# A change to a kernel

A Trainium2 kernel in raw Bass. Each change is traced through the code before it is run; then its result is given, and at the end why.

## The inputs

The reference program's inputs, by name, type and shape:

~~~text
x: float32 [8, 112, 256]
ctx_1024: float32 [8, 375, 256]
mask_SxS2_ik0: int32 [112, 375]
L0_attn_w_qkv: float32 [256, 768]
L0_attn_b_qkv: float32 [768]
L0_attn_w_out: float32 [256, 256]
L0_attn_b_out: float32 [256]
L0_xattn_Wq: float32 [256, 256]
L0_xattn_Wk: float32 [256, 256]
L0_xattn_Wv: float32 [256, 256]
L0_ffn_W1: float32 [1024, 256]
L0_ffn_b1: float32 [1024]
L0_ffn_W2: float32 [256, 1024]
L0_ffn_b2: float32 [256]
~~~

## The kernel

This version passes the check below. Parts that the changes do not touch are left out, as marked.

~~~python
from contextlib import ExitStack
import concourse.bass as bass
from concourse import mybir
ALU = mybir.AluOpType
ACT = mybir.ActivationFunctionType
AX = mybir.AxisListType
F32 = mybir.dt.float32
F32R = mybir.dt.float32r
BF16 = mybir.dt.bfloat16
I32 = mybir.dt.int32
B, S, D = 8, 112, 256
T = B * S
P = 128
KD = D // P
NH, DH = 16, 16
S2 = 375
CC, CP = 3, 125
F = 1024
FB = F // P
TC = 512
HALVES = 2
HB = B // HALVES
HT = HB * S
NG, GH = 4, 4
QUAD = 32
MAGIC = 0x5F3759DF
STRIDE, WINDOW = 32, 64
EPS = 1e-5
BIG = -1.0e30
PARTS = 3
QK = 6 * DH
QKM = QK + 2
Q_RUNS = [(0, 0, 3), (3, 0, 2), (5, 0, 1)]
K_RUNS = [(b, p, 1) for b, p in enumerate((0, 0, 0, 1, 1, 2))]
def build(nc, x, ctx_rows, ctx_cols, mask, w_qkv, b_qk, b_v, w_out, b_out, wq, wk, wv_t,
          w1_t, b1, w2_t, b2, eye, eye_b, k_ones, band, band_t, out):
    with ExitStack() as stack:
        def sb(name, shape, dt=F32, where=stack):
            return where.enter_context(nc.sbuf_tensor(name, shape, dt))
        def bank(name):
            return stack.enter_context(nc.psum_tensor(name, [P, 512], F32))
        def sem(name):
            return stack.enter_context(nc.semaphore(name))
# ... lines 44 to 48 left out
        bqk_s = sb("bqk_s", [P, 4])
        bv_s = sb("bv_s", [S, D])
        bout_s = sb("bout_s", [S, D])
        b1_s = sb("b1_s", [P, FB])
        b2_s = sb("b2_s", [S, D])
        eye_s = sb("eye_s", [P, P])
        eyeb_s = sb("eyeb_s", [P, P], BF16)
        band_s = sb("band_s", [S, S], BF16)
        bandt_s = sb("bandt_s", [S, S], BF16)
        ones_s = sb("ones_s", [P, P])
        mask_i = sb("mask_i", [S, S2], I32)
        mask_s = sb("mask_s", [S, S2])
        x_s = sb("x_s", [S, B, D])
        x1_s = sb("x1_s", [S, B, D])
        xn_s = sb("xn_s", [S, B, D])
# ... lines 64 to 67 left out
        tmp = sb("tmp", [S, 2, B])
        v_s = sb("v_s", [S, B, NH, DH + 1])
        nmax = sb("nmax", [S, NH])
        shift = sb("shift", [NH, 2, S], BF16)
        pt_s = sb("pt_s", [S, 2, GH, S])
        ov_s = sb("ov_s", [P, NG, S])
        rec_s = sb("rec_s", [S, NH])
        o_s = sb("o_s", [S, D])
        ot_s = sb("ot_s", [P, KD, S])
        xr_s = sb("xr_s", [S, D])
        xt_s = sb("xt_s", [P, KD, S])
        tt_s = sb("tt_s", [P, KD, S])
        sc_s = sb("sc_s", [S, S2])
        p2_s = sb("p2_s", [S, S2])
        red_s = sb("red_s", [S, 2])
        rec2_s = sb("rec2_s", [S, 2])
        p2t_s = sb("p2t_s", [CP, CC, S])
        y_s = sb("y_s", [S, D])
        yt_s = sb("yt_s", [P, KD, S])
        w1_s = sb("w1_s", [P, KD, F])
        w2_s = sb("w2_s", [P, FB, D])
        w1_r = sb("w1_r", [P, KD, F], F32R)
        w2_r = sb("w2_r", [P, FB, D], F32R)
        wsum = sb("wsum", [P, 2, 2])
        thr = sb("thr", [P, 2, 3])
        low_s = sb("low_s", [P, 2, TC])
        with ExitStack() as first:
            wqkv_s = sb("wqkv_s", [P, KD, 3 * D], F32, first)
            xn_t = sb("xn_t", [P, KD, T], F32, first)
            part_s = sb("part_s", [P, 2, PARTS, HT], BF16, first)
            rest_s = sb("rest_s", [P, 2, HT], F32, first)
        ctx_r = sb("ctx_r", [CP, B * CC, D])
        with ExitStack() as early:
            q_st = sb("q_st", [QKM, NH, T], BF16, early)
            k_st = sb("k_st", [QKM, NH, T], BF16, early)
            ctx_t = sb("ctx_t", [P, KD, B * S2], F32, early)
        xh_t = sb("xh_t", [P, KD, T], F32R)
        xl_t = sb("xl_t", [P, KD, T], F32R)
        h_s = sb("h_s", [P, 2, HT])
        hh_s = sb("hh_s", [P, FB, T], F32R)
        hl_s = sb("hl_s", [P, FB, T], F32R)
        parts_d = nc.dram_tensor("parts_d", (2, PARTS, P, 2, T), BF16, kind="Internal").ap()
        banks = [bank(f"bank{i}") for i in range(8)]
        def sems(names):
            return [sem(n) for n in names.split()]
        ld_eye, ld_x0, ld_x1, ld_qk, ld_v, ld_c, ld_wx, ld_ctx = sems(
            "ld_eye ld_x0 ld_x1 ld_qk ld_v ld_c ld_wx ld_ctx")
        ld_x = [ld_x0, ld_x1]
        ld_w = sems("ld_w1 ld_w2")
        ones_ok, vones_ok, kones_ok, mask_ok, ovz_ok = sems("ones_ok vones_ok kones_ok mask_ok ovz_ok")
        st_ok, mv_ok, var_ok, root_ok, xn_ok = sems("st_ok mv_ok var_ok root_ok xn_ok")
        xnp_ok, xnt_ok, qkp_ok, p1_ok, r1_ok, p2_ok, p3_ok, vp_ok, v_ok, xb_ok = sems(
            "xnp_ok xnt_ok qkp_ok p1_ok r1_ok p2_ok p3_ok vp_ok v_ok xb_ok")
        pw_ok = sems("pw_ok0 pw_ok1")
        qk_ld = sems("qk_ld0 qk_ld1")
        wa_p, wa_ok, ws_ok, wsp_ok, thr_sum, thr_ok, low_ok, tern_ok = sems(
            "wa_p wa_ok ws_ok wsp_ok thr_sum thr_ok low_ok tern_ok")
        s_ok, max_ok, mt_ok, sh_ok, sl_ok, shift_ld = sems("s_ok max_ok mt_ok sh_ok sl_ok shift_ld")
        st_p, exp_ok, pv_ok, ov_ok, op_ok, rec_ok, o_ok, otp_ok, ot_ok, ao_ok, x1_ok = sems(
            "st_p exp_ok pv_ok ov_ok op_ok rec_ok o_ok otp_ok ot_ok ao_ok x1_ok")
        xr_ok, xtp_ok, xt_ok, ttp_ok, tt_ok, s2_ok, sc_ok, nm2_ok, e2_ok, r2_ok = sems(
            "xr_ok xtp_ok xt_ok ttp_ok tt_ok s2_ok sc_ok nm2_ok e2_ok r2_ok")
        ptp_ok, pt_ok, yp_ok, y_ok, ytp_ok, yt_ok, co_ok, x2_ok = sems(
            "ptp_ok pt_ok yp_ok y_ok ytp_ok yt_ok co_ok x2_ok")
        x3p_ok, x3h_ok, x3l_ok, hp_ok, h_ok, hh_ok, hl_ok, f_ok, y2_ok, xb2_ok, st_out = sems(
            "x3p_ok x3h_ok x3l_ok hp_ok h_ok hh_ok hl_ok f_ok y2_ok xb2_ok st_out")
        def after(eng, signal, count):
            if count > 0:
                eng.wait_ge(signal, count)
        V0, OV, OP, SMALL, AO = 4, 4, 5, 6, 7
        XT, TT, SC, PT, YY, YT, CO = 0, 1, 2, 3, 4, 5, 6
        HID = (2, 7)
        OUT = (3, 4, 5, 6)
        block = stack.enter_context(nc.Block())
        @block.sync
        def _(sp):
            for h in range(HALVES):
                sp.dma_start(x_s[:, HB * h:HB * h + HB, :],
                             x[HB * h:HB * h + HB].rearrange("b s d -> s b d")).then_inc(ld_x[h], 16)
                if h == 0:
                    sp.dma_start(wqkv_s[:, :, 0:2 * D],
                                 w_qkv[:, 0:2 * D].rearrange("(k p) e -> p k e", p=P)).then_inc(ld_qk, 16)
                    sp.dma_start(bqk_s[:], b_qk).then_inc(ld_qk, 16)
            sp.dma_start(wqkv_s[:, :, 2 * D:3 * D],
                         w_qkv[:, 2 * D:3 * D].rearrange("(k p) e -> p k e", p=P)).then_inc(ld_v, 16)
            sp.dma_start(bv_s[:], b_v.partition_broadcast(S)).then_inc(ld_v, 16)
            for w, src in ((wq_s, wq), (wk_s, wk), (wvt_s, wv_t), (wout_s, w_out)):
                sp.dma_start(w[:], src.rearrange("(k p) e -> p k e", p=P)).then_inc(ld_wx, 16)
            for h in range(HALVES):
                for m in range(4):
                    n = 4 * h + m
                    sp.wait_ge(p3_ok, n + 1)
                    sp.dma_start(parts_d[m // 2, :, :, m % 2, HT * h:HT * h + HT].rearrange("c p t -> p c t"),
                                 part_s[:, n % 2]).then_inc(pw_ok[n % 2], 16)
                    if m % 2:
                        side = m // 2
                        for p in range(2):
                            sp.wait_ge(pw_ok[p], 16 * (2 * h + side + 1))
                        dst, runs = ((q_st, Q_RUNS), (k_st, K_RUNS))[side]
                        for row, part, count in runs:
                            sp.dma_start(
                                dst[DH * row:DH * (row + count), :, HT * h:HT * h + HT],
                                parts_d[side, part:part + count, :, :, HT * h:HT * h + HT].rearrange(
                                    "c (d g) k t -> (c d) (g k) t", d=DH)).then_inc(qk_ld[h], 16)
            for b in range(B):
                sp.wait_ge(sl_ok, b + 1)
                for r in range(2):
                    sp.dma_start(q_st[QK + r:QK + r + 1, :, S * b:S * b + S],
                                 shift[:, r, :]).then_inc(shift_ld, 16)
            for b in range(B):
                sp.wait_ge(y2_ok, b + 1)
                sp.dma_start(out[b], x_s[:, b, :]).then_inc(st_out, 16)
            sp.wait_ge(st_out, 16 * B)
        @block.gpsimd
        def _(pool):
            pool.dma_start(eye_s[:], eye).then_inc(ld_eye, 16)
            for dst, src in ((eyeb_s, eye_b), (band_s, band), (bandt_s, band_t), (mask_i, mask),
                             (bout_s, b_out.partition_broadcast(S)), (b2_s, b2.partition_broadcast(S)), (b1_s, b1)):
                pool.dma_start(dst[:], src).then_inc(ld_c, 16)
            pool.memset(ones_s[:], 1.0).then_inc(ones_ok, 1)
            pool.memset(v_s[:, :, :, DH:DH + 1], 1.0).then_inc(vones_ok, 1)
            pool.dma_start(k_st[QK:QKM].rearrange("p h t -> p (h t)"), k_ones).then_inc(kones_ok, 16)
            pool.wait_ge(qk_ld[0], 16 * (len(Q_RUNS) + len(K_RUNS)))
            pool.dma_start(w1_s[:], w1_t.rearrange("(k p) f -> p k f", p=P)).then_inc(ld_w[0], 16)
            pool.wait_ge(qk_ld[1], 16 * (len(Q_RUNS) + len(K_RUNS)))
            pool.dma_start(w2_s[:], w2_t.rearrange("(k p) d -> p k d", p=P)).then_inc(ld_w[1], 16)
            for k in range(KD):
                pool.dma_start(ctx_t[:, k, :], ctx_cols[P * k:P * k + P, :]).then_inc(ld_ctx, 16)
            pool.wait_ge(qkp_ok, 8)
            pool.wait_ge(vp_ok, B)
            for p in range(2):
                pool.wait_ge(pw_ok[p], 16 * 4)
            pool.wait_ge(p3_ok, 8)
            for h in range(HALVES):
                n = B * CC // HALVES
                pool.dma_start(ctx_r[:, n * h:n * h + n, :],
                               ctx_rows.rearrange("(c p) d -> p c d", p=CP)[:, n * h:n * h + n, :]).then_inc(ld_ctx, 16)
            pool.wait_ge(ld_c, 16 * 7)
            pool.wait_ge(xn_ok, B)
            for b in range(B):
                pool.tensor_tensor(x_s[:, b, :], x_s[:, b, :], bout_s[:], ALU.add).then_inc(xb_ok, 1)
            pool.wait_ge(thr_ok, 4)
            for i, (w, t) in enumerate(((w1_s, w1_r), (w2_s, w2_r))):
                wf = w[:].rearrange("p a b -> p (a b)")
                tf = t[:].rearrange("p a b -> p (a b)")
                for c in range(KD * F // TC):
                    n = KD * F // TC * i + c
                    sl = slice(TC * c, TC * c + TC)
                    after(pool, tern_ok, n - 1)
                    pool.tensor_scalar(low_s[:, c % 2, :], wf[:, sl], thr[:, i, 2:3], None, ALU.is_lt).then_inc(low_ok, 1)
                    pool.tensor_scalar(wf[:, sl], wf[:, sl], thr[:, i, 1:2], None, ALU.is_gt).then_inc(low_ok, 1)
                    pool.wait_ge(low_ok, 2 * n + 2)
                    pool.tensor_tensor(tf[:, sl], wf[:, sl], low_s[:, c % 2, :], ALU.subtract).then_inc(tern_ok, 1)
            for b in range(B):
                pool.wait_ge(x2_ok, b + 1)
                pool.tensor_tensor(x_s[:, b, :], x1_s[:, b, :], b2_s[:], ALU.add).then_inc(xb2_ok, 1)
        @block.scalar
        def _(act):
            def wide(n):
                return banks[n][:, 0:KD * S].rearrange("p (k s) -> p k s", k=KD)
            act.wait_ge(ld_qk, 32)
            for h in range(HALVES):
                for k in range(KD):
                    act.wait_ge(xnp_ok, KD * h + k + 1)
                    act.copy(xn_t[:, k, HT * h:HT * h + HT], banks[k][:, 0:HT]).then_inc(xnt_ok, 1)
                for m in range(4):
                    n = 4 * h + m
                    act.wait_ge(qkp_ok, n + 1)
                    after(act, pw_ok[n % 2], 16 * (n // 2))
                    act.activation(part_s[:, n % 2, 0, :], banks[2 + n % 2][:, 0:HT], ACT.Identity,
                                   bias=bqk_s[:, m:m + 1]).then_inc(p1_ok, 1)
                    act.wait_ge(r1_ok, n + 1)
                    act.copy(part_s[:, n % 2, 1, :], rest_s[:, n % 2, :]).then_inc(p2_ok, 1)
            for k in range(KD):
                act.wait_ge(wa_p, k + 1)
                act.copy(wa_s[:, k, :], banks[6 + k][:, 0:D]).then_inc(wa_ok, 1)
            def shift_high(b):
                act.wait_ge(mt_ok, b + 1)
                after(act, shift_ld, 32 * b)
                act.copy(shift[:, 0, :], banks[SMALL][0:NH, 0:S]).then_inc(sh_ok, 1)
            def values_out(b):
                act.wait_ge(pv_ok, NG * b + NG)
                after(act, op_ok, b)
                act.copy(ov_s[:], banks[OV][:, 0:NG * S].rearrange("p (g s) -> p g s", g=NG)).then_inc(ov_ok, 1)
            def probs(b, g):
                n = NG * b + g
                act.wait_ge(st_p, n + 1)
                after(act, pv_ok, n - 1)
                act.activation(pt_s[:, g % 2, :, :],
                               banks[2 + g % 2][0:S, 0:GH * S].rearrange("p (h s) -> p h s", h=GH),
                               ACT.Exp, scale=DH ** -0.5).then_inc(exp_ok, 1)
            def heads_out(b):
                act.wait_ge(otp_ok, b + 1)
                after(act, ao_ok, b)
                act.copy(ot_s[:], wide(SMALL)).then_inc(ot_ok, 1)
            def a_slot(b):
                if 0 <= b - 1 < B:
                    shift_high(b - 1)
                if 0 <= b - 3 < B:
                    values_out(b - 3)
                if 0 <= b - 2 < B:
                    probs(b - 2, 0)
                    probs(b - 2, 1)
                if 0 <= b - 3 < B:
                    heads_out(b - 3)
                if 0 <= b - 2 < B:
                    probs(b - 2, 2)
                    probs(b - 2, 3)
            def norm_out(b):
                act.wait_ge(xtp_ok, b + 1)
                after(act, ttp_ok, b)
                act.copy(xt_s[:], wide(XT)).then_inc(xt_ok, 1)
            def query_out(b):
                act.wait_ge(ttp_ok, b + 1)
                after(act, s2_ok, b)
                act.copy(tt_s[:], wide(TT)).then_inc(tt_ok, 1)
            def x_slot(b):
                if 0 <= b - 1 < B:
                    act.wait_ge(ptp_ok, b)
                    after(act, yp_ok, b - 1)
                    act.copy(p2t_s[:], banks[PT][0:CP, 0:CC * S].rearrange("p (c s) -> p c s", c=CC)).then_inc(pt_ok, 1)
                if b + 1 < B:
                    norm_out(b + 1)
# ... lines 291 to 304 left out
                if 0 <= b - 1 < B:
                    act.wait_ge(ytp_ok, b)
                    after(act, co_ok, b - 1)
                    act.copy(yt_s[:], wide(YT)).then_inc(yt_ok, 1)
            def ffn_in(h):
                for k in range(KD):
                    act.wait_ge(x3p_ok, KD * h + k + 1)
                    act.copy(xh_t[:, k, HT * h:HT * h + HT], banks[k][:, 0:HT]).then_inc(x3h_ok, 1)
            def ffn_hidden(h, f):
                n = FB * h + f
                act.wait_ge(hp_ok, n + 1)
                after(act, hl_ok, n - 1)
                act.activation(h_s[:, n % 2, :], banks[HID[n % 2]][:, 0:HT], ACT.Gelu,
                               bias=b1_s[:, f:f + 1]).then_inc(h_ok, 1)
            for b in range(B + 1):
                a_slot(b)
# ... lines 321 to 324 left out
            for b in range(B + 1):
                if b == B:
                    ffn_in(0)
                x_slot(b)
            act.wait_ge(ld_c, 16 * 7)
            for f in range(FB):
                ffn_hidden(0, f)
# ... lines 332 to 335 left out
        def _(dve):
            def row_stats(n, b):
                dve.bn_stats(stats[:, n, b, :], (x_s if n == 0 else x1_s)[:, b, :]).then_inc(st_ok, 1)
            def inverse_root(n, h):
                cols = slice(HB * h, HB * h + HB)
                call = HALVES * n + h
                dve.wait_ge(st_ok, HB * (call + 1))
                for b in range(HB * h, HB * h + HB):
                    dve.bn_aggr(mv[:, n, b, :], stats[:, n, b, :]).then_inc(mv_ok, 1)
                dve.wait_ge(mv_ok, HB * (call + 1))
                v = var[:, n, cols]
                dve.tensor_scalar(v, mv[:, n, cols, 1], EPS, None, ALU.add).then_inc(var_ok, 1)
                dve.wait_ge(var_ok, call + 1)
                dve.tensor_scalar(root[:, n, 0, cols].bitcast(I32), v.bitcast(I32), -0.5, float(MAGIC),
                                  ALU.mult, ALU.add).then_inc(root_ok, 1)
                for i in range(3):
                    y, done = root[:, n, i, cols], 10 * call + 3 * i
                    dve.wait_ge(root_ok, done + 1)
                    dve.tensor_tensor(tmp[:, 0, cols], y, y, ALU.mult).then_inc(root_ok, 1)
                    dve.wait_ge(root_ok, done + 2)
                    dve.scalar_tensor_tensor(tmp[:, 1, cols], tmp[:, 0, cols], -0.5, v,
                                             ALU.mult, ALU.mult).then_inc(root_ok, 1)
                    dve.wait_ge(root_ok, done + 3)
                    dve.scalar_tensor_tensor(root[:, n, i + 1, cols], tmp[:, 1, cols], 1.5, y,
                                             ALU.add, ALU.mult).then_inc(root_ok, 1)
                dve.wait_ge(root_ok, 10 * (call + 1))
            def normalize(dst, n, b, signal):
                dve.tensor_scalar(dst, (x_s if n == 0 else x1_s)[:, b, :], mv[:, n, b, 0:1], root[:, n, 3, b:b + 1],
                                  ALU.subtract, ALU.mult).then_inc(signal, 1)
            for h in range(HALVES):
                dve.wait_ge(ld_x[h], 16)
                for b in range(HB * h, HB * h + HB):
                    row_stats(0, b)
                inverse_root(0, h)
                for b in range(HB * h, HB * h + HB):
                    normalize(xn_s[:, b, :], 0, b, xn_ok)
            for n in range(8):
                dve.wait_ge(p1_ok, n + 1)
                dve.scalar_tensor_tensor(rest_s[:, n % 2, :], banks[2 + n % 2][:, 0:HT], bqk_s[:, n % 4:n % 4 + 1],
                                         part_s[:, n % 2, 0, :], ALU.add, ALU.subtract).then_inc(r1_ok, 1)
                dve.wait_ge(p2_ok, n + 1)
                dve.tensor_tensor(part_s[:, n % 2, 2, :], rest_s[:, n % 2, :], part_s[:, n % 2, 1, :],
                                  ALU.subtract).then_inc(p3_ok, 1)
            dve.wait_ge(ld_v, 32)
            for b in range(B):
                dve.wait_ge(vp_ok, b + 1)
                dve.tensor_tensor(v_s[:, b, :, 0:DH], banks[V0 + b % 2][0:S, 0:D].rearrange("p (h d) -> p h d", h=NH),
                                  bv_s[:].rearrange("p (h d) -> p h d", h=NH), ALU.add).then_inc(v_ok, 1)
            dve.wait_ge(v_ok, B)
            dve.memset(banks[OV][:, 0:NG * S], 0.0).then_inc(ovz_ok, 1)
            dve.wait_ge(ld_c, 16 * 7)
            dve.tensor_scalar(mask_s[:], mask_i[:], 0.0, BIG, ALU.is_equal, ALU.mult).then_inc(mask_ok, 1)
            def weight_sum(i, k):
                dve.wait_ge(ld_w[i], 16)
                w = (w1_s, w2_s)[i]
                dve.tensor_reduce(wsum[:, i, k:k + 1], w[:].rearrange("p a b -> p (a b)")[:, F * k:F * k + F],
                                  AX.X, ALU.add, apply_absolute_value=True).then_inc(ws_ok, 1)
            def thresholds():
                dve.wait_ge(wsp_ok, 1)
                for i in range(2):
                    dve.tensor_reduce(thr[:, i, 0:1], banks[AO][:, 2 * i:2 * i + 2], AX.X, ALU.add).then_inc(thr_sum, 1)
                    dve.wait_ge(thr_sum, 2 * i + 1)
                    dve.tensor_scalar(thr[:, i, 0:1], thr[:, i, 0:1], 1.0 / (F * D), 1e-8,
                                      ALU.mult, ALU.max).then_inc(thr_sum, 1)
                    dve.wait_ge(thr_sum, 2 * i + 2)
                    for j, c in ((1, 0.5), (2, -0.5)):
                        dve.tensor_scalar(thr[:, i, j:j + 1], thr[:, i, 0:1], c, None, ALU.mult).then_inc(thr_ok, 1)
            def shift_low(b):
                dve.wait_ge(sh_ok, b + 1)
                dve.tensor_tensor(shift[:, 1, :], banks[SMALL][0:NH, 0:S], shift[:, 0, :], ALU.subtract).then_inc(sl_ok, 1)
            def row_max(b, g):
                dve.wait_ge(s_ok, NG * b + g + 1)
                if g == 0:
                    after(dve, mt_ok, b)
                dve.tensor_reduce(nmax[:, GH * g:GH * g + GH],
                                  banks[g % 2][0:S, 0:GH * S].rearrange("p (h s) -> p h s", h=GH),
                                  AX.X, ALU.max, negate=True).then_inc(max_ok, 1)
            def divide(b):
                dve.wait_ge(op_ok, b + 1)
                after(dve, otp_ok, b)
                o = banks[OP][0:S, :].rearrange("p (h d) -> p h d", d=QUAD)
                dve.reciprocal(rec_s[:], o[:, :, DH]).then_inc(rec_ok, 1)
                dve.wait_ge(rec_ok, b + 1)
                dve.tensor_tensor(o_s[:].rearrange("p (h d) -> p h d", h=NH), o[:, :, 0:DH],
                                  rec_s[:].unsqueeze(2).to_broadcast([S, NH, DH]), ALU.mult).then_inc(o_ok, 1)
            def residual(b):
                dve.wait_ge(ao_ok, b + 1)
                dve.wait_ge(xb_ok, b + 1)
                dve.tensor_tensor(x1_s[:, b, :], banks[AO][0:S, 0:D], x_s[:, b, :], ALU.add).then_inc(x1_ok, 1)
                dve.wait_ge(x1_ok, b + 1)
                row_stats(1, b)
            def a_slot(b):
                if 0 <= b - 1 < B:
                    shift_low(b - 1)
                if b < B:
                    row_max(b, 0)
                if 0 <= b - 3 < B:
                    divide(b - 3)
                if b < B:
                    for g in range(1, NG):
                        row_max(b, g)
                if 0 <= b - 3 < B:
                    residual(b - 3)
            def norm_rows(b):
                after(dve, xtp_ok, b)
                normalize(xr_s[:], 1, b, xr_ok)
            def x_slot(b):
                if b < B:
                    dve.wait_ge(s2_ok, b + 1)
                    after(dve, e2_ok, b)
                    dve.scalar_tensor_tensor(sc_s[:], banks[SC][0:S, 0:S2], D ** -0.5, mask_s[:],
                                             ALU.mult, ALU.add).then_inc(sc_ok, 1)
                    dve.wait_ge(sc_ok, b + 1)
                    dve.tensor_reduce(red_s[:, 0:1], sc_s[:], AX.X, ALU.max, negate=True).then_inc(nm2_ok, 1)
                if b + 2 < B:
                    norm_rows(b + 2)
# ... lines 452 to 455 left out
                if 0 <= b - 2 < B:
                    dve.wait_ge(co_ok, b - 1)
                    dve.tensor_tensor(x1_s[:, b - 2, :], banks[CO][0:S, 0:D], x1_s[:, b - 2, :], ALU.add).then_inc(x2_ok, 1)
                    dve.wait_ge(x2_ok, b - 1)
                    row_stats(2, b - 2)
            def ffn_norm(h):
                inverse_root(2, h)
                for b in range(HB * h, HB * h + HB):
                    normalize(xn_s[:, b, :], 2, b, xn_ok)
            def ffn_in(h):
                for k in range(KD):
                    dve.wait_ge(x3h_ok, KD * h + k + 1)
                    dve.tensor_tensor(xl_t[:, k, HT * h:HT * h + HT], banks[k][:, 0:HT],
                                      xh_t[:, k, HT * h:HT * h + HT].bitcast(F32), ALU.subtract).then_inc(x3l_ok, 1)
            def ffn_hidden(h, f):
                n = FB * h + f
                toks = slice(HT * h, HT * h + HT)
                dve.wait_ge(h_ok, n + 1)
                dve.tensor_copy(hh_s[:, f, toks], h_s[:, n % 2, :]).then_inc(hh_ok, 1)
                dve.wait_ge(hh_ok, n + 1)
                dve.tensor_tensor(hl_s[:, f, toks], h_s[:, n % 2, :], hh_s[:, f, toks].bitcast(F32),
                                  ALU.subtract).then_inc(hl_ok, 1)
            def ffn_out(b):
                dve.wait_ge(f_ok, b + 1)
                dve.wait_ge(xb2_ok, b + 1)
                dve.tensor_tensor(x_s[:, b, :], banks[OUT[b % 4]][0:S, 0:D], x_s[:, b, :], ALU.add).then_inc(y2_ok, 1)
            for b in range(B):
                a_slot(b)
# ... lines 484 to 496 left out
            for b in range(B + 2):
                if b == HB + 2:
                    dve.wait_ge(xnp_ok, 4)
                    ffn_norm(0)
                x_slot(b)
# ... lines 502 to 507 left out
            for f in range(FB):
                ffn_hidden(1, f)
                if f % 2:
                    ffn_out(f // 2)
            for b in range(HB, B):
                ffn_out(b)
        @block.tensor
        def _(pe):
            def rows_to_columns(h, first, signal):
                for k in range(KD):
                    for i in range(HB):
                        pe.wait_ge(xn_ok, first + HB * h + i + 1)
                        mm = pe.transpose(banks[k][:, S * i:S * i + S],
                                          xn_s[:, HB * h + i, P * k:P * k + P], eye_s[0:S, 0:S])
                    mm.then_inc(signal, 1)
            def split_over_k(out, lhs, rhs):
                for k in range(KD):
                    mm = pe.matmul(out, lhs(k), rhs(k), start=(k == 0), stop=(k == KD - 1))
                return mm
            pe.wait_ge(ld_eye, 16)
            for h in range(HALVES):
                after(pe, xnt_ok, KD * h)
                rows_to_columns(h, 0, xnp_ok)
                if h == 0:
                    pe.wait_ge(ld_qk, 32)
                pe.wait_ge(xnt_ok, KD * h + KD)
                for m in range(4):
                    n = 4 * h + m
                    after(pe, r1_ok, n - 1)
                    split_over_k(banks[2 + n % 2][:, 0:HT], lambda k: wqkv_s[:, k, P * m:P * m + P],
                                 lambda k: xn_t[:, k, HT * h:HT * h + HT]).then_inc(qkp_ok, 1)
            pe.wait_ge(ld_v, 32)
            for b in range(B):
                after(pe, v_ok, b - 1)
                split_over_k(banks[V0 + b % 2][0:S, 0:D], lambda k: xn_t[:, k, S * b:S * b + S],
                             lambda k: wqkv_s[:, k, 2 * D:3 * D]).then_inc(vp_ok, 1)
            pe.wait_ge(ld_wx, 64)
            for m in range(KD):
                split_over_k(banks[6 + m][:, 0:D], lambda k: wq_s[:, k, P * m:P * m + P],
                             lambda k: wk_s[:, k, :]).then_inc(wa_p, 1)
            def masked_scores(bank, mask, left, right, toks, g, deep, signal):
                s = banks[bank][0:S, 0:GH * S]
                pe.matmul(s, eyeb_s[0:S, 0:S], mask[:].unsqueeze(1).to_broadcast([S, GH, S]), start=True, stop=False)
                for i in range(GH):
                    mm = pe.matmul(s[:, S * i:S * i + S], left[0:deep, GH * g + i, toks], right[0:deep, GH * g + i, toks],
                                   start=False, stop=(i == GH - 1))
                mm.then_inc(signal, 1)
            def scores(b, g):
                after(pe, max_ok, NG * b + g - 1)
                masked_scores(g % 2, band_s, q_st, k_st, slice(S * b, S * b + S), g, QK, s_ok)
            def scores_t(b, g):
                if g == 0:
                    pe.wait_ge(shift_ld, 32 * (b + 1))
                after(pe, exp_ok, NG * b + g - 1)
                masked_scores(2 + g % 2, bandt_s, k_st, q_st, slice(S * b, S * b + S), g, QKM, st_p)
            def values(b, g):
                pe.wait_ge(exp_ok, NG * b + g + 1)
                if g == 0:
                    after(pe, ov_ok, b)
                for i in range(GH):
                    mm = pe.matmul(banks[OV][QUAD * i:QUAD * i + DH + 1, S * g:S * g + S], v_s[:, b, GH * g + i, :],
                                   pt_s[:, g % 2, i, :], start=True, stop=True)
                mm.then_inc(pv_ok, 1)
            def values_to_rows(b):
                pe.wait_ge(ov_ok, b + 1)
                after(pe, o_ok, b)
                for g in range(NG):
                    mm = pe.transpose(banks[OP][0:S, P * g:P * g + P], ov_s[:, g, :], eye_s[:])
                mm.then_inc(op_ok, 1)
            def heads_to_columns(b):
                pe.wait_ge(o_ok, b + 1)
                pe.wait_ge(sl_ok, min(B, b + 3))
                for k in range(KD):
                    mm = pe.transpose(banks[SMALL][:, S * k:S * k + S], o_s[:, P * k:P * k + P], eye_s[0:S, 0:S])
                mm.then_inc(otp_ok, 1)
            def max_to_columns(b):
                pe.wait_ge(max_ok, NG * b + NG)
                after(pe, sl_ok, b)
                after(pe, ot_ok, b - 2)
                pe.transpose(banks[SMALL][0:NH, 0:S], nmax[:], eye_s[0:S, 0:S]).then_inc(mt_ok, 1)
            def project(b):
                pe.wait_ge(ot_ok, b + 1)
                after(pe, x1_ok, b)
                split_over_k(banks[AO][0:S, 0:D], lambda k: ot_s[:, k, :], lambda k: wout_s[:, k, :]).then_inc(ao_ok, 1)
            def a_slot(b):
                for g in range(NG):
                    if b < B:
                        scores(b, g)
                    if 0 <= b - 2 < B:
                        scores_t(b - 2, g)
                        if g:
                            values(b - 2, g - 1)
                    if 0 <= b - 3 < B:
                        if g == 0:
                            values_to_rows(b - 3)
                        if g == 1:
                            heads_to_columns(b - 3)
                        if g == 3:
                            project(b - 3)
                if 0 <= b - 2 < B:
                    values(b - 2, NG - 1)
                if b < B:
                    max_to_columns(b)
            def norm_to_columns(b):
                pe.wait_ge(xr_ok, b + 1)
                after(pe, xt_ok, b)
                for k in range(KD):
                    mm = pe.transpose(banks[XT][:, S * k:S * k + S], xr_s[:, P * k:P * k + P], eye_s[0:S, 0:S])
                mm.then_inc(xtp_ok, 1)
            def queries(b):
                pe.wait_ge(xt_ok, b + 1)
                after(pe, tt_ok, b)
                for m in range(KD):
                    mm = split_over_k(banks[TT][:, S * m:S * m + S], lambda k: wa_s[:, k, P * m:P * m + P],
                                      lambda k: xt_s[:, k, :])
                mm.then_inc(ttp_ok, 1)
            def x_slot(b):
# ... lines 625 to 630 left out
                if b < B:
                    pe.wait_ge(tt_ok, b + 1)
                    after(pe, sc_ok, b)
                    split_over_k(banks[SC][0:S, 0:S2], lambda k: tt_s[:, k, :],
                                 lambda k: ctx_t[:, k, S2 * b:S2 * b + S2]).then_inc(s2_ok, 1)
                if b + 1 < B:
                    norm_to_columns(b + 1)
# ... lines 638 to 646 left out
                if 0 <= b - 2 < B:
                    pe.wait_ge(yt_ok, b - 1)
                    after(pe, x2_ok, b - 2)
                    split_over_k(banks[CO][0:S, 0:D], lambda k: yt_s[:, k, :], lambda k: wvt_s[:, k, :]).then_inc(co_ok, 1)
                if 0 <= b - 1 < B:
                    pe.wait_ge(y_ok, b)
# ... lines 653 to 656 left out
            def ffn_in(h):
                after(pe, x3l_ok, KD * h)
                rows_to_columns(h, B, x3p_ok)
            def ffn_hidden(h, f):
                n = FB * h + f
                if f == 0:
                    pe.wait_ge(x3l_ok, KD * h + KD)
                after(pe, h_ok, n - 1)
                for k in range(KD):
                    for j, part in enumerate((xh_t, xl_t)):
                        mm = pe.matmul(banks[HID[n % 2]][:, 0:HT], w1_r[:, k, P * f:P * f + P],
                                       part[:, k, HT * h:HT * h + HT], start=(k == 0 and j == 0),
                                       stop=(k == KD - 1 and j == 1))
                mm.then_inc(hp_ok, 1)
            def ffn_out(b):
                after(pe, y2_ok, b - 3)
                for f in range(FB):
                    pe.wait_ge(hl_ok, FB * (b // HB) + f + 1)
                    for j, part in enumerate((hh_s, hl_s)):
                        mm = pe.matmul(banks[OUT[b % 4]][0:S, 0:D], part[:, f, S * b:S * b + S], w2_r[:, f, :],
                                       start=(f == 0 and j == 0), stop=(f == FB - 1 and j == 1))
                mm.then_inc(f_ok, 1)
            pe.wait_ge(ld_c, 16 * 7)
            pe.wait_ge(vones_ok, 1)
            pe.wait_ge(kones_ok, 16)
            pe.wait_ge(ovz_ok, 1)
            pe.wait_ge(r1_ok, 8)
            pe.wait_ge(wa_ok, KD)
            for b in range(B + 1):
                if b % HB == 0 and b < B:
                    pe.wait_ge(qk_ld[b // HB], 16 * (len(Q_RUNS) + len(K_RUNS)))
                if b == 6:
                    pe.wait_ge(thr_ok, 4)
                a_slot(b)
                if b == 5:
                    pe.wait_ge(ws_ok, 4)
                    pe.wait_ge(ones_ok, 1)
                    pe.wait_ge(x1_ok, 3)
                    pe.matmul(banks[AO][:, 0:4], ones_s[:], wsum[:].rearrange("p a b -> p (a b)"),
                              start=True, stop=True).then_inc(wsp_ok, 1)
            norm_to_columns(0)
            a_slot(B + 1)
            queries(0)
            pe.wait_ge(ld_ctx, 64)
            a_slot(B + 2)
            for b in range(B + 2):
                if b == B:
                    ffn_in(0)
                x_slot(b)
            pe.wait_ge(tern_ok, 2 * KD * F // TC)
            for f in range(FB):
                ffn_hidden(0, f)
            ffn_in(1)
            for f in range(FB):
                ffn_hidden(1, f)
                if f % 2:
                    ffn_out(f // 2)
            for b in range(HB, B):
                ffn_out(b)
def kernel(**inputs):
# ... lines 717 to 719 left out
    def rows(a):
        return np.ascontiguousarray(a)
# ... lines 722 to 728 left out
    band = np.where(allowed, 0.0, BIG).astype(bf16)
# ... lines 730 to 754 left out
    aps = {name: nc.dram_tensor(name, a.shape, mybir.dt.from_np(a.dtype), kind="ExternalInput").ap()
           for name, a in arrays.items()}
    out = nc.dram_tensor("out", (B, S, D), F32, kind="ExternalOutput").ap()
# ... lines 758 to 760 left out
~~~

## The check

Each version is built for the chip and then run in the instruction-level simulator with its race detector on. The run must end, and the outputs must be finite and agree with the reference within bounds. A version can fail by a data race, a semaphore race, a deadlock, NaN or inf, wrong values, a read of memory that it has not written, or a refusal by the build. The simulator fills memory that was never written with NaN and refuses most reads of bytes that still belong to an earlier tile. The race detector takes semaphore waits and drains, with what follows from them, as order. Queue order serves between TensorE's matmuls and transposes, except in the row-tile case below; on another engine it does not order a compute instruction's write after an earlier compute instruction's read, whatever the distance. It also counts as data races, when nothing orders them, two engines on one PSUM bank and 32-partition quadrant, reads included; two matmuls from different row tiles of one tiling mode into one bank and quadrant; and two Pool instructions in which different Q7 cores both read or both write the same 16 partitions, the cores being counted from each operand's start partition. A wait on an engine's compute instruction covers its earlier compute instructions. Most reads of SBUF or PSUM bytes last written under another tensor's name are refused, padding included.

## Change 1, to the kernel above

~~~diff
--- before.py
+++ after.py
@@ -94,7 +94,7 @@
         with ExitStack() as first:
             wqkv_s = sb("wqkv_s", [P, KD, 3 * D], F32, first)
             xn_t = sb("xn_t", [P, KD, T], F32, first)
-            part_s = sb("part_s", [P, 2, PARTS, HT], BF16, first)
+            part_s = sb("part_s", [P, 4, PARTS, HT], BF16, first)
             rest_s = sb("rest_s", [P, 2, HT], F32, first)
         ctx_r = sb("ctx_r", [CP, B * CC, D])
         with ExitStack() as early:
@@ -118,7 +118,7 @@
         st_ok, mv_ok, var_ok, root_ok, xn_ok = sems("st_ok mv_ok var_ok root_ok xn_ok")
         xnp_ok, xnt_ok, qkp_ok, p1_ok, r1_ok, p2_ok, p3_ok, vp_ok, v_ok, xb_ok = sems(
             "xnp_ok xnt_ok qkp_ok p1_ok r1_ok p2_ok p3_ok vp_ok v_ok xb_ok")
-        pw_ok = sems("pw_ok0 pw_ok1")
+        pw_ok = sems("pw_ok0 pw_ok1 pw_ok2 pw_ok3")
         qk_ld = sems("qk_ld0 qk_ld1")
         wa_p, wa_ok, ws_ok, wsp_ok, thr_sum, thr_ok, low_ok, tern_ok = sems(
             "wa_p wa_ok ws_ok wsp_ok thr_sum thr_ok low_ok tern_ok")
@@ -154,21 +154,15 @@
             for w, src in ((wq_s, wq), (wk_s, wk), (wvt_s, wv_t), (wout_s, w_out)):
                 sp.dma_start(w[:], src.rearrange("(k p) e -> p k e", p=P)).then_inc(ld_wx, 16)
             for h in range(HALVES):
-                for m in range(4):
-                    n = 4 * h + m
-                    sp.wait_ge(p3_ok, n + 1)
-                    sp.dma_start(parts_d[m // 2, :, :, m % 2, HT * h:HT * h + HT].rearrange("c p t -> p c t"),
-                                 part_s[:, n % 2]).then_inc(pw_ok[n % 2], 16)
-                    if m % 2:
-                        side = m // 2
-                        for p in range(2):
-                            sp.wait_ge(pw_ok[p], 16 * (2 * h + side + 1))
-                        dst, runs = ((q_st, Q_RUNS), (k_st, K_RUNS))[side]
-                        for row, part, count in runs:
-                            sp.dma_start(
-                                dst[DH * row:DH * (row + count), :, HT * h:HT * h + HT],
-                                parts_d[side, part:part + count, :, :, HT * h:HT * h + HT].rearrange(
-                                    "c (d g) k t -> (c d) (g k) t", d=DH)).then_inc(qk_ld[h], 16)
+                for side in range(2):
+                    for m in (2 * side, 2 * side + 1):
+                        sp.wait_ge(pw_ok[m], 16 * (h + 1))
+                    dst, runs = ((q_st, Q_RUNS), (k_st, K_RUNS))[side]
+                    for row, part, count in runs:
+                        sp.dma_start(
+                            dst[DH * row:DH * (row + count), :, HT * h:HT * h + HT],
+                            parts_d[side, part:part + count, :, :, HT * h:HT * h + HT].rearrange(
+                                "c (d g) k t -> (c d) (g k) t", d=DH)).then_inc(qk_ld[h], 16)
             for b in range(B):
                 sp.wait_ge(sl_ok, b + 1)
                 for r in range(2):
@@ -180,34 +174,9 @@
             sp.wait_ge(st_out, 16 * B)
         @block.gpsimd
         def _(pool):
-            pool.dma_start(eye_s[:], eye).then_inc(ld_eye, 16)
-            for dst, src in ((eyeb_s, eye_b), (band_s, band), (bandt_s, band_t), (mask_i, mask),
-                             (bout_s, b_out.partition_broadcast(S)), (b2_s, b2.partition_broadcast(S)), (b1_s, b1)):
-                pool.dma_start(dst[:], src).then_inc(ld_c, 16)
-            pool.memset(ones_s[:], 1.0).then_inc(ones_ok, 1)
-            pool.memset(v_s[:, :, :, DH:DH + 1], 1.0).then_inc(vones_ok, 1)
-            pool.dma_start(k_st[QK:QKM].rearrange("p h t -> p (h t)"), k_ones).then_inc(kones_ok, 16)
-            pool.wait_ge(qk_ld[0], 16 * (len(Q_RUNS) + len(K_RUNS)))
-            pool.dma_start(w1_s[:], w1_t.rearrange("(k p) f -> p k f", p=P)).then_inc(ld_w[0], 16)
-            pool.wait_ge(qk_ld[1], 16 * (len(Q_RUNS) + len(K_RUNS)))
-            pool.dma_start(w2_s[:], w2_t.rearrange("(k p) d -> p k d", p=P)).then_inc(ld_w[1], 16)
-            for k in range(KD):
-                pool.dma_start(ctx_t[:, k, :], ctx_cols[P * k:P * k + P, :]).then_inc(ld_ctx, 16)
-            pool.wait_ge(qkp_ok, 8)
-            pool.wait_ge(vp_ok, B)
-            for p in range(2):
-                pool.wait_ge(pw_ok[p], 16 * 4)
-            pool.wait_ge(p3_ok, 8)
-            for h in range(HALVES):
-                n = B * CC // HALVES
-                pool.dma_start(ctx_r[:, n * h:n * h + n, :],
-                               ctx_rows.rearrange("(c p) d -> p c d", p=CP)[:, n * h:n * h + n, :]).then_inc(ld_ctx, 16)
-            pool.wait_ge(ld_c, 16 * 7)
-            pool.wait_ge(xn_ok, B)
-            for b in range(B):
-                pool.tensor_tensor(x_s[:, b, :], x_s[:, b, :], bout_s[:], ALU.add).then_inc(xb_ok, 1)
-            pool.wait_ge(thr_ok, 4)
-            for i, (w, t) in enumerate(((w1_s, w1_r), (w2_s, w2_r))):
+            def ternary(i):
+                pool.wait_ge(thr_ok, 4)
+                w, t = ((w1_s, w1_r), (w2_s, w2_r))[i]
                 wf = w[:].rearrange("p a b -> p (a b)")
                 tf = t[:].rearrange("p a b -> p (a b)")
                 for c in range(KD * F // TC):
@@ -218,6 +187,40 @@
                     pool.tensor_scalar(wf[:, sl], wf[:, sl], thr[:, i, 1:2], None, ALU.is_gt).then_inc(low_ok, 1)
                     pool.wait_ge(low_ok, 2 * n + 2)
                     pool.tensor_tensor(tf[:, sl], wf[:, sl], low_s[:, c % 2, :], ALU.subtract).then_inc(tern_ok, 1)
+            pool.dma_start(eye_s[:], eye).then_inc(ld_eye, 16)
+            for dst, src in ((eyeb_s, eye_b), (band_s, band), (bandt_s, band_t), (mask_i, mask),
+                             (bout_s, b_out.partition_broadcast(S)), (b2_s, b2.partition_broadcast(S)), (b1_s, b1)):
+                pool.dma_start(dst[:], src).then_inc(ld_c, 16)
+            pool.memset(ones_s[:], 1.0).then_inc(ones_ok, 1)
+            pool.memset(v_s[:, :, :, DH:DH + 1], 1.0).then_inc(vones_ok, 1)
+            pool.dma_start(k_st[QK:QKM].rearrange("p h t -> p (h t)"), k_ones).then_inc(kones_ok, 16)
+            for n in range(8):
+                h, m = n // 4, n % 4
+                pool.wait_ge(p3_ok, n + 1)
+                pool.dma_start(parts_d[m // 2, :, :, m % 2, HT * h:HT * h + HT].rearrange("c p t -> p c t"),
+                               part_s[:, m]).then_inc(pw_ok[m], 16)
+            pool.wait_ge(qk_ld[0], 16 * (len(Q_RUNS) + len(K_RUNS)))
+            for k in range(KD):
+                pool.dma_start(w1_s[:, k, :], w1_t[P * k:P * k + P, :]).then_inc(ld_w[0], 16)
+            for k in range(KD):
+                pool.dma_start(w2_s[:, FB // 2 * k:FB // 2 * (k + 1), :],
+                               w2_t.rearrange("(k p) d -> p k d", p=P)[:, FB // 2 * k:FB // 2 * (k + 1), :]).then_inc(ld_w[1], 16)
+            pool.wait_ge(ld_c, 16 * 7)
+            pool.wait_ge(xn_ok, B)
+            for b in range(B):
+                pool.tensor_tensor(x_s[:, b, :], x_s[:, b, :], bout_s[:], ALU.add).then_inc(xb_ok, 1)
+            pool.wait_ge(qk_ld[1], 16 * (len(Q_RUNS) + len(K_RUNS)))
+            pool.wait_ge(qkp_ok, 8)
+            pool.wait_ge(vp_ok, B)
+            pool.wait_ge(p3_ok, 8)
+            for b in range(B):
+                pool.wait_ge(shift_ld, 32 * (b + 1))
+                pool.dma_start(ctx_t[:, :, S2 * b:S2 * b + S2],
+                               ctx_cols[:, S2 * b:S2 * b + S2].rearrange("(k p) t -> p k t", p=P)).then_inc(ld_ctx, 16)
+                pool.dma_start(ctx_r[:, CC * b:CC * b + CC, :],
+                               ctx_rows.rearrange("(c p) d -> p c d", p=CP)[:, CC * b:CC * b + CC, :]).then_inc(ld_ctx, 16)
+                if b >= 6:
+                    ternary(b - 6)
             for b in range(B):
                 pool.wait_ge(x2_ok, b + 1)
                 pool.tensor_tensor(x_s[:, b, :], x1_s[:, b, :], b2_s[:], ALU.add).then_inc(xb2_ok, 1)
@@ -225,19 +228,27 @@
         def _(act):
             def wide(n):
                 return banks[n][:, 0:KD * S].rearrange("p (k s) -> p k s", k=KD)
-            act.wait_ge(ld_qk, 32)
-            for h in range(HALVES):
+            def rows_out(h):
                 for k in range(KD):
                     act.wait_ge(xnp_ok, KD * h + k + 1)
                     act.copy(xn_t[:, k, HT * h:HT * h + HT], banks[k][:, 0:HT]).then_inc(xnt_ok, 1)
-                for m in range(4):
-                    n = 4 * h + m
-                    act.wait_ge(qkp_ok, n + 1)
-                    after(act, pw_ok[n % 2], 16 * (n // 2))
-                    act.activation(part_s[:, n % 2, 0, :], banks[2 + n % 2][:, 0:HT], ACT.Identity,
-                                   bias=bqk_s[:, m:m + 1]).then_inc(p1_ok, 1)
-                    act.wait_ge(r1_ok, n + 1)
-                    act.copy(part_s[:, n % 2, 1, :], rest_s[:, n % 2, :]).then_inc(p2_ok, 1)
+            def first_part(n):
+                act.wait_ge(qkp_ok, n + 1)
+                after(act, pw_ok[n % 4], 16 * (n // 4))
+                act.activation(part_s[:, n % 4, 0, :], banks[2 + n % 2][:, 0:HT], ACT.Identity,
+                               bias=bqk_s[:, n % 4:n % 4 + 1]).then_inc(p1_ok, 1)
+            def second_part(n):
+                act.wait_ge(r1_ok, n + 1)
+                act.copy(part_s[:, n % 4, 1, :], rest_s[:, n % 2, :]).then_inc(p2_ok, 1)
+            rows_out(0)
+            act.wait_ge(ld_qk, 32)
+            first_part(0)
+            for n in range(1, 8):
+                if n == 2:
+                    rows_out(1)
+                first_part(n)
+                second_part(n - 1)
+            second_part(7)
             for k in range(KD):
                 act.wait_ge(wa_p, k + 1)
                 act.copy(wa_s[:, k, :], banks[6 + k][:, 0:D]).then_inc(wa_ok, 1)
@@ -369,24 +380,40 @@
                 inverse_root(0, h)
                 for b in range(HB * h, HB * h + HB):
                     normalize(xn_s[:, b, :], 0, b, xn_ok)
-            for n in range(8):
+            def remainder(n):
                 dve.wait_ge(p1_ok, n + 1)
+                after(dve, p3_ok, n - 1)
                 dve.scalar_tensor_tensor(rest_s[:, n % 2, :], banks[2 + n % 2][:, 0:HT], bqk_s[:, n % 4:n % 4 + 1],
-                                         part_s[:, n % 2, 0, :], ALU.add, ALU.subtract).then_inc(r1_ok, 1)
+                                         part_s[:, n % 4, 0, :], ALU.add, ALU.subtract).then_inc(r1_ok, 1)
+            def third_part(n):
                 dve.wait_ge(p2_ok, n + 1)
-                dve.tensor_tensor(part_s[:, n % 2, 2, :], rest_s[:, n % 2, :], part_s[:, n % 2, 1, :],
+                dve.tensor_tensor(part_s[:, n % 4, 2, :], rest_s[:, n % 2, :], part_s[:, n % 4, 1, :],
                                   ALU.subtract).then_inc(p3_ok, 1)
-            dve.wait_ge(ld_v, 32)
-            for b in range(B):
-                dve.wait_ge(vp_ok, b + 1)
-                dve.tensor_tensor(v_s[:, b, :, 0:DH], banks[V0 + b % 2][0:S, 0:D].rearrange("p (h d) -> p h d", h=NH),
-                                  bv_s[:].rearrange("p (h d) -> p h d", h=NH), ALU.add).then_inc(v_ok, 1)
+            def add_value_bias(h):
+                dve.wait_ge(ld_v, 32)
+                for b in range(HB * h, HB * h + HB):
+                    dve.wait_ge(vp_ok, b + 1)
+                    dve.tensor_tensor(v_s[:, b, :, 0:DH],
+                                      banks[V0 + b % 2][0:S, 0:D].rearrange("p (h d) -> p h d", h=NH),
+                                      bv_s[:].rearrange("p (h d) -> p h d", h=NH), ALU.add).then_inc(v_ok, 1)
+            remainder(0)
+            for n in range(1, 4):
+                remainder(n)
+                third_part(n - 1)
+            third_part(3)
+            add_value_bias(0)
+            remainder(4)
+            for n in range(5, 8):
+                remainder(n)
+                third_part(n - 1)
+            third_part(7)
+            add_value_bias(1)
             dve.wait_ge(v_ok, B)
             dve.memset(banks[OV][:, 0:NG * S], 0.0).then_inc(ovz_ok, 1)
             dve.wait_ge(ld_c, 16 * 7)
             dve.tensor_scalar(mask_s[:], mask_i[:], 0.0, BIG, ALU.is_equal, ALU.mult).then_inc(mask_ok, 1)
             def weight_sum(i, k):
-                dve.wait_ge(ld_w[i], 16)
+                dve.wait_ge(ld_w[i], 32)
                 w = (w1_s, w2_s)[i]
                 dve.tensor_reduce(wsum[:, i, k:k + 1], w[:].rearrange("p a b -> p (a b)")[:, F * k:F * k + F],
                                   AX.X, ALU.add, apply_absolute_value=True).then_inc(ws_ok, 1)
@@ -524,23 +551,32 @@
                 for k in range(KD):
                     mm = pe.matmul(out, lhs(k), rhs(k), start=(k == 0), stop=(k == KD - 1))
                 return mm
-            pe.wait_ge(ld_eye, 16)
-            for h in range(HALVES):
-                after(pe, xnt_ok, KD * h)
-                rows_to_columns(h, 0, xnp_ok)
-                if h == 0:
-                    pe.wait_ge(ld_qk, 32)
-                pe.wait_ge(xnt_ok, KD * h + KD)
-                for m in range(4):
-                    n = 4 * h + m
-                    after(pe, r1_ok, n - 1)
-                    split_over_k(banks[2 + n % 2][:, 0:HT], lambda k: wqkv_s[:, k, P * m:P * m + P],
-                                 lambda k: xn_t[:, k, HT * h:HT * h + HT]).then_inc(qkp_ok, 1)
-            pe.wait_ge(ld_v, 32)
-            for b in range(B):
+            def query_key_block(n):
+                h, m = n // 4, n % 4
+                after(pe, r1_ok, n - 1)
+                split_over_k(banks[2 + n % 2][:, 0:HT], lambda k: wqkv_s[:, k, P * m:P * m + P],
+                             lambda k: xn_t[:, k, HT * h:HT * h + HT]).then_inc(qkp_ok, 1)
+            def value_rows(b):
                 after(pe, v_ok, b - 1)
                 split_over_k(banks[V0 + b % 2][0:S, 0:D], lambda k: xn_t[:, k, S * b:S * b + S],
                              lambda k: wqkv_s[:, k, 2 * D:3 * D]).then_inc(vp_ok, 1)
+            pe.wait_ge(ld_eye, 16)
+            rows_to_columns(0, 0, xnp_ok)
+            pe.wait_ge(ld_qk, 32)
+            pe.wait_ge(xnt_ok, KD)
+            query_key_block(0)
+            query_key_block(1)
+            rows_to_columns(1, 0, xnp_ok)
+            query_key_block(2)
+            query_key_block(3)
+            pe.wait_ge(ld_v, 32)
+            for b in range(HB):
+                value_rows(b)
+            pe.wait_ge(xnt_ok, 2 * KD)
+            for n in range(4, 8):
+                query_key_block(n)
+            for b in range(HB, B):
+                value_rows(b)
             pe.wait_ge(ld_wx, 64)
             for m in range(KD):
                 split_over_k(banks[6 + m][:, 0:D], lambda k: wq_s[:, k, P * m:P * m + P],
@@ -697,7 +733,7 @@
             norm_to_columns(0)
             a_slot(B + 1)
             queries(0)
-            pe.wait_ge(ld_ctx, 64)
+            pe.wait_ge(ld_ctx, 32 * B)
             a_slot(B + 2)
             for b in range(B + 2):
                 if b == B:
~~~

### Trace

1. The diff, in order.
 - `part_s` goes from 2 slots to 4. It sits in the `first` stack, ahead of `rest_s`.
 - `pw_ok` goes from 2 semaphores to 4.
 - Sync drops the writes to `parts_d`. It waits on `pw_ok[m]` at `16 * (h + 1)`, then fills `q_st` and `k_st`.
 - Pool takes the `parts_d` writes, splits the `w1_s`/`w2_s` loads in two, moves the `x_s` bias add earlier, loads `ctx_t`/`ctx_r` per batch behind `shift_ld`, and calls `ternary` at b = 6, 7.
 - Scalar: `rows_out`, `first_part` and `second_part` are skewed by one block. Among its buffers are `part_s`, `rest_s`, banks 0 to 3.
 - Vector: `remainder` and `third_part` are skewed. `add_value_bias(0)` sits between blocks 3 and 4. `ld_w` waits become 32.
 - Tensor: blocks 0, 1, rows of half 1, blocks 2, 3, values 0 to 3, blocks 4 to 7, values 4 to 7. The `ld_ctx` wait becomes `32 * B`.

2. Does the larger `part_s` disturb the memory reused after `first` closes? Bytes per partition: `wqkv_s` 2·768·4 = 6144; `xn_t` 2·896·4 = 7168; `part_s` was 2·3·448·2 = 5376 and is now 10752; `rest_s` 2·448·4 = 3584. The old total is 22272, the new one 27648. `ctx_r` is allocated when `first` has been released and takes 24·256·4 = 24576, so it starts where `wqkv_s` did. `q_st` follows at offset 24576. Before the change `first` ended at 22272, below `q_st`. Now `rest_s` covers 24064 to 27648: slot 0 is 24064 to 25856, slot 1 is 25856 to 27648. Thus `q_st` shares 24576 to 27648 with `rest_s`.

3. Which bytes of that overlap does the first `q_st` load touch? A head row of `q_st` is 896·2 = 1792 bytes. For h = 0 the tokens 0 to 447 of head 0 are 24576 to 25472, inside `rest_s` slot 0. Head 1 is 26368 to 27264, inside slot 1. The run `(0, 0, 3)` writes partitions 0 to 47, and `rest_s` uses all 128.

4. Is that load ordered against the users of `rest_s`? Sync waits `sp.wait_ge(pw_ok[m], 16 * (h + 1))` for m = 0, 1, that is, for the Pool-issued DMAs of blocks 0 and 1. The second follows `pool.wait_ge(p3_ok, n + 1)` with n = 1, so p3_ok ≥ 2, given by `third_part(1)`. Vector order is remainder(0), remainder(1), third_part(0), remainder(2), third_part(1), remainder(3), third_part(2), third_part(3). A wait on `third_part(1)` covers remainder(2).

5. It does not cover remainder(3), which writes `rest_s[:, 1, :]` and waits only on p1_ok ≥ 4 and p3_ok ≥ 2. Nothing makes it wait for `qk_ld[0]`, and nothing makes Sync wait for r1_ok ≥ 4 or p3_ok ≥ 3. The DMA writes 26368 to 27264 on partitions 0 to 47 while remainder(3) writes the same bytes. `third_part(2)` and `second_part(2)` likewise read slot 0 with no order against the head 0 bytes. This is a data race on every schedule.

6. Do both sides execute? first_part(3) needs qkp_ok ≥ 4. Block 3 on Tensor needs r1_ok ≥ 2, which remainder(1) gives after p1_ok ≥ 2. So remainder(3) runs. The Pool DMAs of blocks 0 and 1 need only p3_ok 1 and 2, after eye, constants, memsets and `k_ones`, none of which wait. Sync's earlier DMAs do not wait either. Both accesses are reached.

7. Can the skewed order finish? Scalar's loop trip n = 4 runs `first_part(4)` and then `second_part(3)`. `first_part(4)` waits qkp_ok ≥ 5, from Tensor block 4. Ahead of it Tensor runs values 0 to 3, and `after(pe, v_ok, b - 1)` at b = 2 waits v_ok ≥ 1. The only v_ok increment is in `add_value_bias`, behind `third_part(3)`, which waits p2_ok ≥ 4, from `second_part(3)`. The chain closes: Scalar on Tensor, Tensor on Vector, Vector on Scalar. This is a deadlock on every schedule.

8. Which comes earlier? At the stall p3_ok has reached 3, so Pool has issued blocks 0, 1 and 2, and Sync can pass m = 0, 1 and issue the `q_st` loads. Remainder(3) and third_part(2) do not depend on the stuck instructions. The DMAs in flight still finish before no progress is possible, so the racing pair is executed before the run comes to rest.

9. Are slot reuse and banks otherwise sound in the skew? Remainder(2) rewrites `rest_s` slot 0 after p3_ok ≥ 1, and third_part(0) had waited for second_part(0). Bank 2 is reused by block 2 after r1_ok ≥ 1, and remainder(0) itself followed p1_ok ≥ 1, so both readers are done. Half 1 transposes into banks 0 and 1 come after `pe.wait_ge(xnt_ok, KD)`, which closes Scalar's reads.

10. Is the `part_s` handover sound? Slot m is rewritten at block m + 4 after `after(act, pw_ok[n % 4], 16 * (n // 4))`, a full 16 from the only DMA on that semaphore so far. The Trainium skill's page "DMA: Bandwidth & Descriptors" says the full 16 means all data has landed, so this closes.

11. Weight counts: two DMAs per `ld_w[i]` give 32, matching the new wait. `ld_ctx` gets 2 per batch, 32·8 = 256, matching `32 * B`. The Pool load waits on `shift_ld` and `ternary` lies beyond the stall. x_slot is partly left out, but the verdict does not need it.

12. Forecast: two certain faults. The unordered `q_st` DMA against `rest_s` in remainder(3) and third_part(2) is met while the queues still move. The three-engine wait cycle shows only once all has stopped. The data race is expected to be reported first, with the deadlock as the alternative if the overlap goes unreported.

Verdict before the run: it fails with a data race (chance of passing: 2 in 100).

### Result

The version failed with a data race.

~~~text
RaceCondition: Single-core race (core 0)
WRITE(q_st) without proper synchronization with prior op READ(rest_s) which is DVE instruction #53, but this WRITE is only synchronized with DVE instructions through #51. The current op is SDMA packets on HWDGE queue of SP (qSPDynamicHW) engines 0,1,2,3,4,5,6,7,8,9,10,11,12,13,14,15 (#10 on engine 0).
Prior Instruction I-770 : DVE TensorTensor wait:S[p2_ok]>=3 out=[dt.bfloat16@part_s_set+3584:[[5376, 128], [1, 448]]] in=[dt.float32@rest_s_set:[[896, 128], [1, 448]], dt.bfloat16@part_s_set+3136:[[5376, 128], [1, 448]]] op=AluOpType.subtract  update:S[p3_ok]++1
Current Instruction I-64 :  SP DMACopy wait:S[pw_ok1]>=16 out=[dt.bfloat16@q_st_set:[[14336, 48], [896, 16], [1, 448]]] in=[dt.bfloat16@parts_d_set:[[896, 768], [1, 1], [1, 448]]] queue=qSPDynamicHW mode=Copy oob_is_err=True cce_op=AluOpType.bypass single_packet=False ant_dge_precooked=False  update:S[qk_ld0]+=16
~~~

## Trying a fix

Step 5 found this: I-770 with p2_ok>=3 is third_part(2), DVE #53, reading `rest_s` slot 0. I-64, the first `q_st` load after pw_ok1>=16, is ordered only through third_part(1), #51. The repair also breaks step 7's wait cycle.

~~~diff
--- before.py
+++ after.py
@@ -96,5 +96,5 @@
             xn_t = sb("xn_t", [P, KD, T], F32, first)
             part_s = sb("part_s", [P, 4, PARTS, HT], BF16, first)
-            rest_s = sb("rest_s", [P, 2, HT], F32, first)
+            rest_s = low_s[:, :, 0:HT]
         ctx_r = sb("ctx_r", [CP, B * CC, D])
         with ExitStack() as early:
@@ -401,6 +401,6 @@
                 remainder(n)
                 third_part(n - 1)
+            add_value_bias(0)
             third_part(3)
-            add_value_bias(0)
             remainder(4)
             for n in range(5, 8):
~~~

With the remainder in `low_s`, `first` ends at 24064 bytes, below `q_st` at 24576, at no cost in space. The first ternary write follows p3_ok at 8, which closes the old reads. Adding value bias before third_part(3) lets Tensor reach block 4, which first_part(4) needs. Slot 0 of `part_s` is still guarded by pw_ok. The remaining risk lies in the later Pool order and the left-out lines. Chance of passing: 85 in 100.

The patched version passed the check.

The pass shows that the two hunks together suffice; neither was run alone, and the patched version was not run on a chip. The first hunk cures the overlap by taking the buffer off the reused bytes. The second cures step 7's cycle by code reading, keeps Scalar's skew and puts third_part(3) behind four bias adds. Issuing second_part(3) before first_part(4) on Scalar would also break that cycle.

## Why change 1 failed

The deciding rule is the check's: two accesses to the same bytes, at least one of them a write, on different engines or between an engine and a DMA, must be ordered by semaphore waits or drains. Before the change `first` ended below `q_st`, and that distance was the protection. The wait cycle has its own rule: no engine may wait on work that needs a later instruction of its own queue. On a chip the DMA and the Vector instruction are equally unordered, so data can be lost; whether timing hides it was not run.

The trace in hindsight. The forecast was right, and by the real cause. Steps 2 to 5 decided it. Step 5 named both third_part(2) and remainder(3); the message confirms the first and does not name the second.

Step 7's wait cycle also stands in the code. The failing run stopped at the race, so the deadlock itself was not run. That run agrees with step 8, which put the race first.

To carry over. When a buffer grows inside a region whose bytes are reused after it closes, add up the offsets of both layouts and, for each new overlap, find the waits that cover the last use of the old buffer on every engine. When a pipeline is skewed across engines, walk the boundary trip where another phase was inserted on one engine.
